# A change to a kernel

A Trainium2 kernel in Tile for eight cores. Each change is traced through the code before it is run; then its result is given, and at the end why.

## The inputs

From the reference program:

~~~python
kernel_name = 'mk_xattn_ffn_d2_seqx_r8_277810'
~~~

The reference program's inputs, by name, type and shape, before any split over the cores:

~~~text
x: bfloat16 [8, 128, 128]
ctx_768: bfloat16 [8, 77, 96]
L0_xattn_q_w: bfloat16 [128, 128]
L0_xattn_q_b: bfloat16 [128]
L0_xattn_kv_w: bfloat16 [96, 256]
L0_xattn_kv_b: bfloat16 [256]
L0_xattn_proj_w: bfloat16 [128, 128]
L0_xattn_proj_b: bfloat16 [128]
L0_ffn_norm_scale: bfloat16 [128]
L0_ffn_wg: bfloat16 [128, 16]
L0_ffn_bg: bfloat16 [16]
L0_ffn_w1: bfloat16 [16, 128, 256]
L0_ffn_b1: bfloat16 [16, 256]
L0_ffn_w2: bfloat16 [16, 128, 128]
L0_ffn_b2: bfloat16 [16, 128]
L1_xattn_Wq: bfloat16 [128, 1024]
L1_xattn_Wk: bfloat16 [96, 1024]
L1_xattn_Wv: bfloat16 [96, 1024]
L1_xattn_Wo: bfloat16 [1024, 128]
L1_xattn_bo: bfloat16 [128]
L1_ffn_Wr: bfloat16 [128, 8]
L1_ffn_br: bfloat16 [8]
L1_ffn_W1: bfloat16 [8, 128, 512]
L1_ffn_b1: bfloat16 [8, 512]
L1_ffn_W2: bfloat16 [8, 512, 128]
L1_ffn_b2: bfloat16 [8, 128]
~~~

## The kernel

This version passes the check below.

~~~python
import ml_dtypes
import numpy as np
from concourse import bass, mybir
BF = mybir.dt.bfloat16
F32 = mybir.dt.float32
AF = mybir.ActivationFunctionType
ALU = mybir.AluOpType
AX = mybir.AxisListType
NH = 16
NK = 77
HM = NH * NK
EPS = 1e-5
SILU7 = float(11.914 / (1.0 + np.exp(-11.914)))
GROUPS = [(0, 6), (6, 11), (11, 16)]
C16_HSEL = 0
C16_SELA = HM
C16_SELB = C16_SELA + 512
C16_HEX = C16_SELB + 512
C16_N = C16_HEX
def input_shard_spec():
    cores = ("core_a", "core_b", "hbm")
    return {"x": (cores, None, None), "ctx_768": (cores, None, None)}
def _consts():
    bf = ml_dtypes.bfloat16
    hst = np.zeros((128, 10, 16))
    for c in range(8):
        hst[:77, c, 2 * c] = 1
        hst[77:, c, 2 * c + 1] = 1
    for g in range(2):
        for c in range(4):
            hst[26 * c:26 * c + 26, 8 + g, 2 * (4 * g + c) + 1] = 1
    c128 = hst.reshape(128, 160)
    c16 = np.zeros((16, C16_N))
    for c in range(8):
        c16[2 * c, C16_HSEL + 128 * c:C16_HSEL + 128 * c + 77] = 1
        c16[2 * c + 1, C16_HSEL + 128 * c + 77:C16_HSEL + 128 * c + 128] = 1
        c16[2 * c + 1, C16_HSEL + 1024 + 26 * c:C16_HSEL + 1024 + 26 * c + 26] = 1
    for k in range(4):
        c16[k, C16_SELA + 128 * k:C16_SELA + 128 * k + 128] = 1
        c16[k, C16_SELB + 128 * k:C16_SELB + 128 * k + 128] = 1
    c16[4, C16_SELB:C16_SELB + 512] = 1
    return c128.astype(bf), c16.astype(bf)
def kernel(tc, ins, outs):
    nc = tc.nc
    PE, DVE, ACT, POOL, SP = nc.tensor, nc.vector, nc.scalar, nc.gpsimd, nc.sync
    c128_np, c16_np = _consts()
    c128_d = nc.inline_tensor(c128_np, name="c128")
    c16_d = nc.inline_tensor(c16_np, name="c16")
    EN = mybir.EngineType
    with (
        tc.sbuf_pool(name="cst", bufs=1) as cp,
        tc.sbuf_pool(name="wk", bufs=1) as wp,
        tc.psum_pool(name="ps", bufs=6) as pp,
        tc.psum_pool(name="acc", bufs=1) as accp,
        tc.psum_pool(name="wm", bufs=1) as wmp,
    ):
        def ps(shape, dt=F32):
            return pp.tile(shape, dt, name="ps", tag="ps")
        def acc():
            return accp.tile([128, 128], F32, name="acc", tag="acc")
        def ct(name, shape, dt=BF):
            return cp.tile(shape, dt, name=name)
        def wt(name, shape, dt=BF):
            return wp.tile(shape, dt, name=name)
        def load(eng, name, shape, src, dt=BF):
            t = ct(name, shape, dt)
            eng.dma_start(out=t[:], in_=src)
            return t
        def fill(eng, name, shape, value=0.0):
            t = ct(name, shape)
            flat = t[:]
            if len(shape) == 3:
                flat = flat.rearrange("p a b -> p (a b)")
            if eng is POOL:
                v = np.array([value, value], dtype=ml_dtypes.bfloat16).view(np.float32)[0]
                eng.memset(flat.bitcast(F32), float(v))
            else:
                eng.memset(flat, value)
            return t
        order = tc.manual_schedule(engines={EN.PE, EN.DVE, EN.Activation, EN.Pool, EN.SP})
        order.__enter__()
        identb = fill(POOL, "identb", [128, 128])
        ident = identb[:]
        POOL.affine_select(out=ident, in_=ident, compare_op=ALU.not_equal, fill=1.0, base=0, pattern=[[-1, 128]], channel_multiplier=1)
        EPS1 = EPS * EPS / (1.0 + EPS)
        lnst = {}
        for name in ("ln0", "ln1", "ln2", "ln3"):
            lnst[name] = ct(name + "_st", [128, 9], F32)
        one2 = float(np.array([1, 1], dtype=ml_dtypes.bfloat16).view(np.float32)[0])
        onec = ct("onec", [128, 1], F32)
        DVE.memset(onec[:], one2)
        zt = fill(DVE, "zt", [128, 512])
        kX = fill(DVE, "kX", [128, 2176])
        cZ = fill(DVE, "cZ", [128, 206])
        cL = fill(DVE, "cL", [97, 182])
        DVE.memset(cZ[96:97, 77:154], 1.0)
        DVE.memset(cL[96:97, 78:104], 1.0)
        kv9 = fill(DVE, "kv9", [97, 144])
        kv9v = kv9[:].rearrange("p (h x) -> p h x", x=9)
        DVE.memset(kv9v[96:97, :, 8:9], 1.0)
        for name in ("ln0", "ln1", "ln2", "ln3"):
            DVE.memset(lnst[name][:, 6:8], 0.0)
            DVE.memset(lnst[name][:, 8:9], 128 * (EPS1 if name == "ln1" else EPS))
        mhalf = ct("mhalf", [128, 1], F32)
        POOL.memset(mhalf[:], -0.5)
        czh = fill(POOL, "czh", [128, HM])
        nm0 = [fill(POOL, f"nm0{k}", [128, 128]) for k in range(2)]
        x_sb = load(SP, "x_sb", [128, 128], ins["x"][0, :, :])
        ctx_sb = load(SP, "ctx_sb", [NK, 96], ins["ctx_768"][0, :, :])
        kvw = ct("kvw", [97, 256])
        SP.dma_start(out=kvw[0:96, :], in_=ins["L0_xattn_kv_w"][:, :])
        SP.dma_start(out=kvw[96:97, :], in_=ins["L0_xattn_kv_b"][:].unsqueeze(0))
        ACT.preload_act_table(AF.Exp)
        ones = ct("ones", [128, 4096])
        onesf = ones[:].bitcast(F32)
        ACT.copy(onesf[:, 0:768], onec[:].to_broadcast([128, 768]))
        ACT.copy(onesf[:, 768:1280], onec[:].to_broadcast([128, 512]))
        qw = load(SP, "qw", [128, 128], ins["L0_xattn_q_w"][:, :])
        qbc = load(SP, "qbc", [128, 1], ins["L0_xattn_q_b"][:].unsqueeze(1))
        SP.dma_start(out=czh[0:16, :], in_=c16_d[:, 0:HM])
        c128 = load(SP, "c128_sb", [128, 160], c128_d[:, :])
        pw = load(SP, "pw", [128, 128], ins["L0_xattn_proj_w"][:, :])
        pbB = load(SP, "pbB", [128, 128], ins["L0_xattn_proj_b"][:].partition_broadcast(128))
        Wk = load(SP, "Wk", [96, 1024], ins["L1_xattn_Wk"][:, :])
        Wq = load(SP, "Wq", [128, 1024], ins["L1_xattn_Wq"][:, :])
        nsB = load(SP, "nsB", [128, 128], ins["L0_ffn_norm_scale"][:].partition_broadcast(128))
        wm = wmp.tile([128, 512], F32, name="wm")
        def warm(n, w=128):
            for _ in range(n):
                PE.matmul(wm[:, 0:w], zt[:, 0:128], zt[:, 0:w], start=True, stop=True)
        hst = c128[:].rearrange("p (b h) -> p b h", b=10)
        hsel = czh[:]
        identf = ct("identf", [128, 128], F32)
        A1 = ct("A1", [128, HM])
        def stats(src, name):
            st = lnst[name]
            DVE.bn_stats(st[:, 0:6], src)
            mv = wt(name + "_mv", [128, 2], F32)
            DVE.bn_aggr(mv[:], st[:])
            return mv
        def rstd(var, name):
            sc = wt(name + "_rs", [128, 1], F32)
            POOL.tensor_tensor(sc[:], var, mhalf[:], op=ALU.pow)
            return sc
        def center(out, src, mv):
            DVE.tensor_scalar(out, src, mv[:, 0:1], None, op0=ALU.subtract)
        def diag(sc, name):
            t = wt(name, [128, 128])
            DVE.tensor_scalar(t[:], ident, sc[:], None, op0=ALU.mult)
            return t
        def left_keys(K, KL, k):
            POOL.tensor_copy(
                KL[:, 104 * k:104 * k + 104].rearrange("p (c m) -> p c m", m=26),
                K[:, 616 * k:616 * k + 616].rearrange("p (c m) -> p c m", m=154)[:, :, 128:154],
            )
        warm(5, 512)
        mv0 = stats(x_sb[:], "ln0")
        sc0 = rstd(mv0[:, 1:2], "ln0")
        nsc = load(SP, "nsc", [128, 1], ins["L0_ffn_norm_scale"][:].unsqueeze(1))
        bgB = load(SP, "bgB", [128, 16], ins["L0_ffn_bg"][:].partition_broadcast(128))
        cz = fill(POOL, "cz", [128, C16_N - HM])
        POOL.memset(onesf[:, 1280:2048], one2)
        SP.dma_start(out=cz[0:16, :], in_=c16_d[:, HM:C16_N])
        b1rows = bass.AP(ins["L0_ffn_b1"], 0, [[2, 4], [1, 4090]])
        SP.dma_start(out=ones[0:4, 0:4090], in_=b1rows)
        w1 = load(SP, "w1", [128, 16, 256], ins["L0_ffn_w1"][:, :, :].rearrange("e h i -> h e i"))
        wg = load(SP, "wg", [128, 16], ins["L0_ffn_wg"][:, :])
        xn = wt("xn0", [128, 128])
        center(xn[:], x_sb[:], mv0)
        ct_ps = ps([96, NK], BF)
        PE.transpose(ct_ps[:], ctx_sb[:], ident[0:NK, 0:NK])
        warm(6)
        ACT.copy(cZ[0:96, 77:154], ct_ps[:])
        DVE.tensor_copy(
            kX[0:97, :].rearrange("p (h x) -> p h x", x=136)[:, :, 0:8],
            kvw[:, 0:128].rearrange("p (h d) -> p h d", d=8),
        )
        dg0 = diag(sc0, "dg0")
        ctxT1 = cZ[0:97, 77:154]
        winA = cZ[0:97, 77:205]
        winB = cZ[0:97, 0:128]
        K0 = ct("K0", [128, HM])
        def keys0(i, between=None):
            h0, h1 = GROUPS[i]
            t = ps([128, h1 - h0, NK])
            for h in range(h0, h1):
                if between and h == h0 + 2:
                    between()
                PE.matmul(t[:, h - h0, :], kX[:, 128 * h:128 * h + 128], cZ[:, 77:154], start=(h == h0), stop=(h == h1 - 1))
            ACT.copy(K0[:, h0 * NK:h1 * NK], t[:].rearrange("p h m -> p (h m)"))
        xt_ps = ps([128, 128])
        keys0(0, lambda: PE.matmul(xt_ps[:], xn[:], dg0[:], start=True, stop=True))
        xnT0 = wt("xnT0", [128, 128])
        DVE.tensor_copy(xnT0[:], xt_ps[:])
        DVE.tensor_copy(kv9v[:, :, 0:8], kvw[:, 128:256].rearrange("p (h d) -> p h d", d=8))
        q_ps = ps([128, 128])
        keys0(1, lambda: PE.matmul(q_ps[:], qw[:], xnT0[:], start=True, stop=True))
        qT = wt("qT", [128, 128])
        DVE.tensor_scalar(qT[:], q_ps[:], qbc[:], 8 ** -0.5, op0=ALU.add, op1=ALU.mult)
        keys0(2)
        DVE.tensor_copy(cL[0:96, 78:104], cZ[0:96, 128:154])
        sels = (cz[:, 0:512], cz[:, 512:1024])
        KL0 = ct("KL0", [128, 208])
        left_keys(K0, KL0, 0)
        left_keys(K0, KL0, 1)
        POOL.tensor_copy(identf[:], ident)
        xpb = wt("xpb", [128, 128], F32)
        POOL.tensor_add(xpb[:], x_sb[:], pbB[:])
        b2z = fill(POOL, "b2z", [128, 128])
        b2r = fill(POOL, "b2r", [128, 128])
        brow = fill(POOL, "brow", [128, 128])
        ohb = fill(POOL, "ohb", [128, 128])
        Z = fill(POOL, "Z", [128, 256])
        w2 = load(SP, "w2", [128, 16, 128], ins["L0_ffn_w2"][:, :, :].rearrange("e (q j) h -> (e q) j h", q=8))
        SP.dma_start(out=b2z[0:128:8, :], in_=ins["L0_ffn_b2"][:, :])
        Wv = load(SP, "Wv", [96, 1024], ins["L1_xattn_Wv"][:, :])
        boB = load(SP, "boB", [128, 128], ins["L1_xattn_bo"][:].partition_broadcast(128))
        Wo = load(SP, "Wo", [128, 8, 128], ins["L1_xattn_Wo"][:, :].rearrange("(c p) h -> p c h", p=128))
        wr = load(SP, "wr", [128, 8], ins["L1_ffn_Wr"][:, :])
        brB = load(SP, "brB", [128, 8], ins["L1_ffn_br"][:].partition_broadcast(128))
        b1e = load(SP, "b1e", [8, 512], ins["L1_ffn_b1"][:, :])
        SP.dma_start(out=b2r[0:8, :], in_=ins["L1_ffn_b2"][:, :])
        W2 = load(SP, "W2", [128, 8, 4, 128], ins["L1_ffn_W2"][:, :, :].rearrange("e (p c) h -> p e c h", c=4))
        W1 = load(SP, "W1", [128, 8, 512], ins["L1_ffn_W1"][:, :, :].rearrange("e h f -> h e f"))
        def attention_probs(lhs, rows, K, KL, nm, name, scale=None, after=None, between=None):
            so, sl = [None] * 2, [None] * 2
            def scores(i):
                s = ps([128, 4, NK])
                PE.matmul(s[:].rearrange("p h m -> p (h m)"), rows, K[:, 4 * i * NK:4 * (i + 1) * NK], start=True, stop=True)
                return s
            def rowmax(i, s):
                DVE.tensor_reduce(nm[i // 2][:, 4 * i:4 * i + 4], s[:], axis=AX.X, op=ALU.max, negate=True)
            def scores_t(k):
                sl[k] = ps([104, 128])
                PE.matmul(sl[k][:], KL[:, 104 * k:104 * k + 104], lhs, start=True, stop=False)
                so[k] = ps([128, 4, 128])
                for c in range(4):
                    o = 154 * (4 * k + c)
                    PE.matmul(so[k][:, c, :], K[:, o:o + 128], lhs, start=(c == 0), stop=False)
            def shift(k):
                if scale:
                    nt = (acc() if k == 0 else ps([128, 128]))[:]
                    PE.matmul(nt, nm[k][:], scale, start=True, stop=True)
                else:
                    nt = accp.tile([128, 128], BF, name="nt", tag="acc")[:]
                    PE.transpose(nt, nm[k][:], ident)
                nmT = wt(f"{name}_nmT{k}", [128, 128])
                (ACT.copy if k == 0 else DVE.tensor_copy)(nmT[:], nt)
                return nmT
            def probs(k, nmT):
                PE.matmul(sl[k][:], hsel[:, 1024 + 104 * k:1128 + 104 * k], nmT[:], start=False, stop=True)
                PTL = wt(f"{name}_PTL{k}", [104, 128])
                ACT.activation(PTL[:], sl[k][:], AF.Exp)
                for c in range(4):
                    o = 128 * (4 * k + c)
                    PE.matmul(so[k][:, c, :], hsel[:, o:o + 128], nmT[:], start=False, stop=(c == 3))
                PT = wt(f"{name}_PT{k}", [128, 4, 128])
                ACT.activation(PT[:], so[k][:], AF.Exp)
                return PT, PTL
            sc = [scores(i) for i in range(2)]
            if after:
                after()
            sc += [scores(i) for i in range(2, 4)]
            rowmax(0, sc[0])
            rowmax(1, sc[1])
            scores_t(0)
            n0 = shift(0)
            rowmax(2, sc[2])
            rowmax(3, sc[3])
            if not scale:
                between()
            scores_t(1)
            if scale:
                n1 = shift(1)
                pa = probs(0, n0)
                between()
            else:
                pa = probs(0, n0)
                n1 = shift(1)
            return pa, probs(1, n1)
        WqT = ct("WqT", [128, 8, 128])
        u0_ps = ps([128, 144])
        o0 = wt("o0", [128, 128])
        rc0 = wt("rc0", [128, NH], F32)
        def out0(k):
            PT, PTL = P0[k]
            for c in range(4):
                cc = 4 * k + c
                PE.matmul(u0_ps[:, 18 * cc:18 * cc + 18], PT[:, c, :], V0[:, 18 * cc:18 * cc + 18], start=(cc == 0), stop=False)
            uo = u0_ps[:].rearrange("p (g c a x) -> p g c a x", g=2, c=4, a=2)[:, k, :, 1, :]
            PE.matmul(uo, PTL[:], VL0[:, 36 * k:36 * k + 36], start=False, stop=(k == 1))
        VV = []
        def values0():
            v_ps = ps([128, 216])
            for a, win in enumerate((winA, winB)):
                PE.matmul(v_ps[:, 72 * a:72 * a + 72], win, kv9[:].rearrange("p (c a x) -> p a c x", a=2, x=9)[:, a], start=(a == 0), stop=False)
            vl = v_ps[0:104, 144:216].rearrange("p (g c x) -> p g c x", g=2, c=4)
            for c in range(4):
                PE.matmul(
                    vl[:, :, c, :], cL[:, 78 - 26 * c:182 - 26 * c],
                    kv9[:].rearrange("p (g c a x) -> p g c a x", g=2, c=4, a=2)[:, :, c, 1, :], start=False, stop=(c == 3),
                )
            V0 = ct("V0", [128, 144])
            DVE.tensor_copy(V0[:].rearrange("p (c a x) -> p a c x", a=2, x=9), v_ps[:, 0:144].rearrange("p (a c x) -> p a c x", a=2, x=9))
            VL0 = ct("VL0", [104, 72])
            DVE.tensor_copy(VL0[:], v_ps[0:104, 144:216])
            VV.extend((V0, VL0))
        P0 = attention_probs(qT[:], qT[:], K0, KL0, nm0, "a0", between=values0)
        V0, VL0 = VV
        ACT.preload_act_table(AF.Silu)
        out0(0)
        out0(1)
        wt_ps = ps([128, 8, 128], BF)
        for c in range(8):
            PE.transpose(wt_ps[:, c, :], Wq[:, c * 128:(c + 1) * 128], ident)
        ACT.copy(WqT[:], wt_ps[:])
        warm(4)
        u0v = u0_ps[:].rearrange("p (h x) -> p h x", x=9)
        DVE.reciprocal(rc0[:].unsqueeze(2), u0v[:, :, 8:9])
        DVE.tensor_tensor(
            o0[:].rearrange("p (h d) -> p h d", d=8), u0v[:, :, 0:8], rc0[:].unsqueeze(2).to_broadcast([128, NH, 8]), op=ALU.mult
        )
        Kx1 = fill(POOL, "Kx1", [128, 8 * 154])
        nm1 = [ct(f"nm1{k}", [128, 128], F32) for k in range(2)]
        for t in nm1:
            POOL.memset(t[:], 0.0)
        VL1 = fill(POOL, "VL1", [104, 8, 128])
        bgh = ct("bgh", [128, 16], F32)
        POOL.tensor_scalar(bgh[:], bgB[:], 0.5, 0.0, op0=ALU.mult, op1=ALU.add)
        nsf = ct("nsf", [128, 1], F32)
        POOL.tensor_scalar(nsf[:], nsc[:], (1.0 + EPS) ** -0.5, 0.0, op0=ALU.mult, op1=ALU.add)
        ot_ps = ps([128, 128], BF)
        PE.transpose(ot_ps[:], o0[:], ident)
        oT0 = wt("oT0", [128, 128])
        DVE.tensor_copy(oT0[:], ot_ps[:])
        pr = ps([128, 128])
        PE.matmul(pr[:], identf[:], xpb[:], start=True, stop=False)
        warm(2)
        PE.matmul(pr[:], oT0[:], pw[:], start=False, stop=True)
        mv1 = stats(pr[:], "ln1")
        x1 = wt("x1", [128, 128], F32)
        ACT.copy(x1[:], pr[:])
        Kx1v = Kx1[:].rearrange("p (c a m) -> p c a m", c=8, a=2)
        kk = []
        for (c0, c1) in ((0, 6), (6, 8)):
            t = ps([128, c1 - c0, NK])
            for c in range(c0, c1):
                PE.matmul(t[:, c - c0, :], Wk[:, c * 128:(c + 1) * 128], cZ[0:96, 77:154], start=(c == c0), stop=(c == c1 - 1))
            kk.append(t)
        def keys1(i):
            (c0, c1), t = ((0, 6), (6, 8))[i], kk[i]
            ACT.mul(Kx1v[0:64, c0:c1, 0, :], t[0:64, :, :], 0.125)
            ACT.mul(Kx1v[64:128, c0:c1, 1, :], t[64:128, :, :], 0.125)
        keys1(0)
        sc1 = rstd(mv1[:, 1:2], "ln1")
        wgf = ct("wgf", [128, 16], F32)
        POOL.tensor_scalar(wgf[:], wg[:], nsf[:], 0.5, op0=ALU.mult, op1=ALU.mult)
        xf = wt("xf1", [128, 128], F32)
        center(xf[:], x1[:], mv1)
        xb = wt("xb1", [128, 128])
        DVE.scalar_tensor_tensor(xb[:], x1[:], mv1[:, 0:1], nsB[:], op0=ALU.subtract, op1=ALU.mult)
        vl1 = wt("vl1", [128, 1], F32)
        DVE.tensor_scalar(vl1[:], mv1[:, 1:2], EPS - EPS1, None, op0=ALU.add)
        rsl = rstd(vl1[:], "ln1b")
        dg1 = wt("dg1", [128, 128])
        DVE.tensor_scalar(dg1[:], ident, sc1[:], (1.0 + EPS) ** -0.5, op0=ALU.mult, op1=ALU.mult)
        recs = [wt(f"rec{k}", [128, 8]) for k in range(2)]
        recb = [wt(f"recb{k}", [128, 8, 64]) for k in range(2)]
        w1v = w1[:].rearrange("h e (i j ab) -> h j ab (e i)", i=8, j=16)
        AB = {}
        def moe0_bias(g, ab):
            t = ps([128, 4, 128])
            o = 8 * g + ab
            PE.matmul(t[:].rearrange("p k t -> p (k t)"), ones[:, o:o + 32 * 127 + 1:32], sels[ab], start=True, stop=False)
            AB[g, ab] = t
        def moe0_mm(g, ab):
            if (g, ab) not in AB:
                moe0_bias(g, ab)
            t = AB[g, ab]
            for k in range(4):
                PE.matmul(t[:, k, :], w1v[:, 4 * g + k, ab, :], xT1[:], start=False, stop=(k == 3))
            return t
        xt1f_ps = wm[:, 0:128]
        xt1_ps = acc()
        for g, ab in ((0, 1), (0, 0), (1, 1)):
            moe0_bias(g, ab)
        PE.transpose(xt1f_ps, xf[:], identf[:])
        PE.matmul(xt1_ps[:], xb[:], dg1[:], start=True, stop=True)
        xT1f = wt("xT1f", [128, 128], F32)
        ACT.copy(xT1f[:], xt1f_ps)
        keys1(1)
        xT1 = wt("xT1", [128, 128])
        DVE.tensor_copy(xT1[:], xt1_ps[:])
        lg_ps = wm[:, 128:144]
        PE.matmul(lg_ps, xT1f[:], wgf[:], start=True, stop=True)
        def t0(n, g, dt=BF):
            return wt(f"{n}_{g}", [128, 4, 128], dt)
        def b_act(g, t):
            r = t0("br", g)
            ACT.copy(r[:], t[:])
            return r
        def u_act(g, t):
            u = t0("ur", g)
            ACT.activation(u[:], t[:], AF.Silu, scale=1.702)
            return u
        def u_min(g, r):
            u = t0("u", g)
            DVE.tensor_scalar(u[:], r[:], SILU7, 1.0 / 1.702, op0=ALU.min, op1=ALU.mult)
            return u
        def clip(g, r):
            b = t0("b", g)
            DVE.tensor_scalar(b[:], r[:], 8.0, -6.0, op0=ALU.min, op1=ALU.max)
            return b
        def mul(eng, n, g, p, q):
            o = t0(n, g)
            eng.tensor_tensor(o[:], p, q, op=ALU.mult)
            return o
        def w2mm(g, pG):
            for k in range(4):
                j = 4 * g + k
                PE.matmul(y0[:], pG[:, k, :], w2[:, j, :], start=False, stop=(j == 15))
        A, B = [None] * 4, [None] * 4
        lg = wt("lg0", [128, 16], F32)
        DVE.scalar_tensor_tensor(lg[:], lg_ps, sc1[:], bgh[:], op0=ALU.mult, op1=ALU.add)
        m8 = wt("m8", [128, 8], F32)
        DVE.max(m8[:], lg[:])
        ge = wt("ge", [128, 16, 8])
        th = wt("th", [128, 16], F32)
        top = wt("top", [128, 16], F32)
        DVE.tensor_scalar(top[:], lg[:], m8[:, 3:4], None, op0=ALU.is_ge)
        ACT.activation(th[:], lg[:], AF.Tanh, bias=m8[:, 0:1], scale=-1.0)
        A[0] = moe0_mm(0, 0)
        ur0 = u_act(0, A[0])
        B[0] = moe0_mm(0, 1)
        B[1] = moe0_mm(1, 1)
        br1 = b_act(1, B[1])
        A[1] = moe0_mm(1, 0)
        ur1 = u_act(1, A[1])
        B[2] = moe0_mm(2, 1)
        rd = wt("rd", [128, 16], F32)
        dn = wt("dn", [128, 16], F32)
        x1l = wt("x1l", [128, 128], F32)
        POOL.tensor_scalar(x1l[:], x1[:], mv1[:, 0:1], rsl[:], op0=ALU.subtract, op1=ALU.mult)
        POOL.tensor_add(x1l[:], x1l[:], x1[:])
        b0 = t0("b", 0)
        DVE.tensor_scalar(b0[:, 0:2, :], B[0][:, 0:2, :], 8.0, -6.0, op0=ALU.min, op1=ALU.max)
        DVE.tensor_scalar(dn[:], th[:], 1.0, None, op0=ALU.add)
        DVE.tensor_scalar(b0[:, 2:4, :], B[0][:, 2:4, :], 8.0, -6.0, op0=ALU.min, op1=ALU.max)
        DVE.reciprocal(rd[:], dn[:])
        u0 = u_min(0, ur0)
        DVE.scalar_tensor_tensor(
            ge[:], rd[:].unsqueeze(2).to_broadcast([128, 16, 8]), 0.5, top[:].unsqueeze(2).to_broadcast([128, 16, 8]), op0=ALU.subtract, op1=ALU.mult
        )
        G_ps = wm[:, 256:384]
        PE.matmul(G_ps, ge[:].rearrange("p e q -> p (e q)"), ident, start=True, stop=True)
        G = wt("G", [128, 128])
        ACT.copy(G[:], G_ps)
        br2 = b_act(2, B[2])
        Gb = G[:].unsqueeze(1).to_broadcast([128, 4, 128])
        q0 = mul(DVE, "q", 0, u0[:], b0[:])
        g0 = mul(POOL, "pG", 0, q0[:], Gb)
        B[3] = moe0_mm(3, 1)
        br3 = b_act(3, B[3])
        A[2] = moe0_mm(2, 0)
        ur2 = u_act(2, A[2])
        A[3] = moe0_mm(3, 0)
        ur3 = u_act(3, A[3])
        b1 = clip(1, br1)
        u1 = u_min(1, ur1)
        gs = wt("gs0", [128, 1], F32)
        DVE.reduce_sum(gs[:], ge[:, :, 0], axis=AX.X)
        q1 = mul(DVE, "q", 1, u1[:], b1[:])
        g1 = mul(POOL, "pG", 1, q1[:], Gb)
        b2 = clip(2, br2)
        h2 = mul(DVE, "q", 2, b2[:], Gb)
        b3 = clip(3, br3)
        u2 = u_min(2, ur2)
        h3 = mul(DVE, "q", 3, b3[:], Gb)
        u3 = u_min(3, ur3)
        g2 = t0("pG", 2)
        DVE.tensor_tensor(g2[:, 0:3, :], u2[:, 0:3, :], h2[:, 0:3, :], op=ALU.mult)
        POOL.tensor_tensor(g2[:, 3:4, :], u2[:, 3:4, :], h2[:, 3:4, :], op=ALU.mult)
        g3 = mul(DVE, "pG", 3, u3[:], h3[:])
        y0 = acc()
        PE.matmul(y0[:], G[:], b2z[:], start=True, stop=False)
        grs = wt("grs0", [128, 1], F32)
        DVE.reciprocal(grs[:], gs[:])
        bt_ps = ps([128, 4, 8], BF)
        b1ev = b1e[:].rearrange("e (p c) -> e c p", c=4)
        for c in range(4):
            PE.transpose(bt_ps[:, c, :], b1ev[:, c, :], ident[0:8, 0:8])
        b1p = ct("b1p", [128, 8, 4])
        ACT.copy(b1p[:].rearrange("p e c -> p c e"), bt_ps[:])
        ACT.preload_act_table(AF.Exp)
        w2mm(0, g0)
        b1rows = bass.AP(ins["L1_ffn_b1"], 0, [[1, 4], [1, 4093]])
        SP.dma_start(out=ones[0:4, 0:4093], in_=b1rows)
        Zv = Z[:, 0:128].rearrange("p (e c i) -> p e c i", c=4, i=8)
        POOL.tensor_scalar(Zv[:, 1:4:2], b1p[:, 5:8:2, :].unsqueeze(3).to_broadcast([128, 2, 4, 8]), 0.0, -1.0, op0=ALU.max, op1=ALU.mult)
        POOL.tensor_scalar(Zv[:, 0:4:2], b1p[:, 4:8:2, :].unsqueeze(3).to_broadcast([128, 2, 4, 8]), 0.0, 0.0, op0=ALU.min, op1=ALU.add)
        for e in (4, 6):
            POOL.tensor_copy(Zv[:, e - 4, :, e], b1p[:, e, :])
        for e in (5, 7):
            POOL.memset(Zv[:, e - 4, :, e], 0.0)
        at = []
        def keys1_mm(c0, c1):
            t = ps([128, c1 - c0, 154])
            for c in range(c0, c1):
                PE.matmul(t[:, c - c0, :], WqT[:, c, :], Kx1[:, 154 * c:154 * c + 154], start=(c == c0), stop=(c == c1 - 1))
            at.append((c0, c1, t))
        keys1_mm(0, 3)
        keys1_mm(3, 6)
        w2mm(1, g1)
        keys1_mm(6, 8)
        w2mm(2, g2)
        w2mm(3, g3)
        V1 = ct("V1", [128, 8, 128])
        Wvv = Wv[:].rearrange("p (c a d) -> p a c d", a=2, d=64)
        vt = []
        for k in range(2):
            t = ps([128, 2, 4, 64])
            for a, win in enumerate((winA, winB)):
                PE.matmul(t[:, a].rearrange("p c d -> p (c d)"), win[0:96, :], Wvv[:, a, 4 * k:4 * k + 4, :], start=(a == 0), stop=(a == 1))
            vt.append(t)
        vl_ps = ps([104, 2, 4, 64])
        for c in range(4):
            PE.matmul(vl_ps[:, :, c, :], cL[0:96, 78 - 26 * c:182 - 26 * c], Wvv[:, 1, c:8:4, :], start=(c == 0), stop=(c == 3))
        for c0, c1, t in at:
            ACT.copy(A1[:, c0 * 154:c1 * 154], t[:].rearrange("p c m -> p (c m)"))
        for k in range(2):
            ACT.copy(V1[:, 4 * k:4 * k + 4, :].rearrange("p c (a d) -> p a c d", a=2), vt[k][:])
        ACT.copy(VL1[:, :, 64:128], vl_ps[:].rearrange("p g c d -> p (g c) d"))
        x2 = wt("x2", [128, 128], F32)
        DVE.scalar_tensor_tensor(x2[:], y0[:], grs[:], x1l[:], op0=ALU.mult, op1=ALU.add)
        mv2 = stats(x2[:], "ln2")
        sc2 = rstd(mv2[:, 1:2], "ln2")
        KL1 = ct("KL1", [128, 208])
        for k in range(2):
            left_keys(A1, KL1, k)
        x2b = wt("x2b", [128, 128], F32)
        POOL.tensor_add(x2b[:], x2[:], boB[:])
        brow_ps = wm[:, 128:256]
        ZC = [(e, c) for e in range(4, 8) for c in range(4)]
        def brow_mm(i0, i1):
            if i0 == 0:
                PE.matmul(brow_ps, ident, b2r[:], start=True, stop=False)
            for e, c in ZC[i0:i1]:
                PE.matmul(brow_ps, Z[:, 32 * e - 128 + 8 * c:32 * e + 8 * c], W2[:, e, c, :], start=False, stop=(e == 7 and c == 3))
        brow_mm(0, 6)
        xn2 = wt("xn2", [128, 128])
        center(xn2[:], x2[:], mv2)
        xr2_ps = ps([128, 128], BF)
        PE.transpose(xr2_ps[:], xn2[:], ident)
        brow_mm(6, 9)
        xR2 = wt("xR2", [128, 128])
        DVE.tensor_copy(xR2[:], xr2_ps[:])
        dg2 = diag(sc2, "dg2")
        dgf2 = wt("dgf2", [128, 128], F32)
        POOL.tensor_copy(dgf2[:], dg2[:])
        def scaled_tokens():
            xt2_ps = ps([128, 128])
            PE.matmul(xt2_ps[:], xn2[:], dg2[:], start=True, stop=True)
            ACT.copy(xT2[:], xt2_ps[:])
        xT2 = wt("xT2", [128, 128])
        nb1 = ct("nb1", [128, 8, 4])
        POOL.tensor_scalar(nb1[:], b1p[:], -1.0, 0.0, op0=ALU.mult, op1=ALU.add)
        wrf = ct("wrf", [128, 8], F32)
        POOL.tensor_copy(wrf[:], wr[:])
        rr, uu, us = [], [], []
        def finish_heads(k):
            oT = wt(f"oT1_{k}", [128, 4, 128])
            for c0, c1 in ((0, 2), (2, 4)):
                DVE.tensor_tensor(oT[:, c0:c1, :], rr[k][:, c0:c1, :], us[k][:, c0:c1, :], op=ALU.mult)
            for c in range(4):
                PE.matmul(ao[:], oT[:, c, :], Wo[:, 4 * k + c, :], start=False, stop=(k == 1 and c == 3))
        def head_sums(k, PT, PTL):
            sm = ps([128, 8])
            PE.matmul(sm[:], PTL[:], hst[0:104, 8 + k, 8 * k:8 * k + 8], start=True, stop=False)
            for c in range(4):
                PE.matmul(sm[:], PT[:, c, :], hst[:, 4 * k + c, 8 * k:8 * k + 8], start=False, stop=(c == 3))
            with nc.allow_low_precision(reason="softmax normalizer"):
                DVE.reciprocal(recs[k][:], sm[:])
            DVE.tensor_copy(recb[k][:], recs[k][:].unsqueeze(2).to_broadcast([128, 8, 64]))
        def head_out(k, PT, PTL, c0, c1):
            if c0 == 0:
                uu.append(ps([128, 4, 128]))
            for c in range(c0, c1):
                PE.matmul(uu[k][:, c, :], V1[:, 4 * k + c, :], PT[:, c, :], start=(c == 0), stop=False)
                PE.matmul(uu[k][:, c, :], VL1[:, 4 * k + c, :], PTL[:], start=False, stop=(c == 3))
            if c1 == 4:
                us.append(wt(f"us{k}", [128, 4, 128]))
                for h0, h1 in ((0, 2), (2, 4)):
                    ACT.copy(us[k][:, h0:h1, :], uu[k][:, h0:h1, :])
        def head_scale(k):
            rr.append(ps([128, 4, 128]))
            for c in range(4):
                PE.matmul(rr[k][:, c, :], recb[k][:, 2 * c:2 * c + 2, :].rearrange("p a d -> p (a d)"), ident, start=(c == 0), stop=(c == 3))
        keep1 = attention_probs(xT2[:], xR2[:], A1, KL1, nm1, "a1", dgf2[:], scaled_tokens, lambda: brow_mm(9, 12))
        brow_mm(12, 16)
        head_sums(0, *keep1[0])
        head_out(0, *keep1[0], 0, 4)
        head_sums(1, *keep1[1])
        head_out(1, *keep1[1], 0, 2)
        head_scale(0)
        head_out(1, *keep1[1], 2, 4)
        head_scale(1)
        ACT.copy(brow[0:8, :], brow_ps[0:8, :])
        def moe1_bias(e, h):
            PE.matmul(h[:].rearrange("p c t -> p (c t)"), ones[:, 512 * e:512 * e + 509:4], sels[0], start=True, stop=False)
            return h
        h = [None] * 8
        r = [None] * 8
        xt3_ps = ps([128, 128])
        h[1] = moe1_bias(1, ps([128, 4, 128]))
        ao = acc()
        PE.matmul(ao[:], identf[:], x2b[:], start=True, stop=False)
        finish_heads(0)
        h[3] = moe1_bias(3, ps([128, 4, 128]))
        finish_heads(1)
        mv3 = stats(ao[:], "ln3")
        x3 = wt("x3", [128, 128], F32)
        ACT.copy(x3[:], ao[:])
        sc3 = rstd(mv3[:, 1:2], "ln3")
        for e in (2, 5, 7):
            h[e] = moe1_bias(e, ps([128, 4, 128]))
        h[0] = moe1_bias(0, accp.tile([128, 4, 128], F32, name="h0", tag="acc"))
        xf3 = wt("xf3", [128, 128], F32)
        center(xf3[:], x3[:], mv3)
        xb3 = wt("xb3", [128, 128])
        center(xb3[:], x3[:], mv3)
        dg3 = diag(sc3, "dg3")
        xt3f_ps = wm[:, 0:128]
        PE.transpose(xt3f_ps, xf3[:], identf[:])
        PE.matmul(xt3_ps[:], xb3[:], dg3[:], start=True, stop=True)
        xT3f = wt("xT3f", [128, 128], F32)
        DVE.tensor_copy(xT3f[:], xt3f_ps)
        xT3 = wt("xT3", [128, 128])
        ACT.copy(xT3[:], xt3_ps[:])
        W1v = W1[:].rearrange("h e (p c) -> h e c p", c=4)
        def moe1_h(e, c0=0, c1=4):
            first = h[e] is None
            if first:
                h[e] = ps([128, 4, 128])
            for c in range(c0, c1):
                PE.matmul(h[e][:, c, :], W1v[:, e, c, :], xT3[:] if e < 4 else xM[:, e - 4, :], start=first and c == 0, stop=(c == 3))
        def moe1_r(e):
            r[e] = wt(f"r_{e}", [128, 4, 128])
            if e == 2:
                DVE.tensor_scalar(r[e][:], h[e][:], 0.0, None, op0=ALU.max)
            elif e in (4, 6):
                DVE.tensor_tensor(r[e][:], h[e][:], nb1[:, e, :].unsqueeze(2).to_broadcast([128, 4, 128]), op=ALU.max)
            else:
                ACT.activation(r[e][:], h[e][:], AF.Relu)
        def moe1_y(e, out, start, stop):
            for c in range(4):
                PE.matmul(out, r[e][:, c, :], W2[:, e, c, :], start=start and c == 0, stop=stop and c == 3)
        lr_ps = wm[:, 256:264]
        PE.matmul(lr_ps, xT3f[:], wrf[:], start=True, stop=True)
        lr = wt("lr", [128, 8], F32)
        DVE.scalar_tensor_tensor(lr[:], lr_ps, sc3[:], brB[:], op0=ALU.mult, op1=ALU.add)
        moe1_h(1)
        moe1_r(1)
        moe1_h(3)
        moe1_r(3)
        moe1_h(2)
        moe1_h(0, 0, 2)
        nmx1 = wt("nmx1", [128, 1], F32)
        DVE.tensor_reduce(nmx1[:], lr[:], axis=AX.X, op=ALU.max, negate=True)
        DVE.tensor_scalar(ohb[:, 0:8], lr[:], nmx1[:], 0.0, op0=ALU.add, op1=ALU.is_ge)
        oT = ps([128, 4, 128])
        for e in range(4, 8):
            PE.matmul(oT[:, e - 4, :], ohb[:, e:e + 1].to_broadcast([128, 128]), ident, start=(e == 4), stop=(e == 7))
        moe1_h(0, 2, 4)
        moe1_r(0)
        moe1_r(2)
        xM = wt("xM", [128, 4, 128])
        DVE.tensor_tensor(xM[:], oT[:], xT3[:].unsqueeze(1).to_broadcast([128, 4, 128]), op=ALU.mult)
        oh = wt("oh", [128, 8], F32)
        POOL.tensor_copy(oh[:], ohb[:, 0:8])
        D = {}
        for e in (2, 0):
            D[e] = wt(f"D{e}", [128, 128])
            POOL.tensor_scalar(D[e][:], ident, oh[:, e:e + 1], 0.0, op0=ALU.mult, op1=ALU.add)
        ex1 = wt("ex1", [128, 8], F32)
        gsum = wt("gsum1", [128, 1], F32)
        ACT.activation(ex1[:], lr[:], AF.Exp, bias=nmx1[:], accum_out=gsum[:])
        gate = wt("gate1", [128, 1], F32)
        DVE.reciprocal(gate[:], gsum[:])
        goh = wt("goh", [128, 8], F32)
        DVE.tensor_scalar(goh[:], ohb[:, 0:8], gate[:], None, op0=ALU.mult)
        yA, yB = ps([128, 2, 128]), ps([128, 2, 128])
        ohT = wt("ohT", [128, 128])
        ohT_ps = wm[:, 384:512]
        yb = wt("yb", [128, 2, 128])
        xs = [x3]
        def add_own(e, y):
            t = wt(f"xs{e}", [128, 128], F32)
            DVE.scalar_tensor_tensor(t[:], y, goh[:, e:e + 1], xs[-1][:], op0=ALU.mult, op1=ALU.add)
            xs.append(t)
        moe1_y(1, yA[:, 0, :], True, False)
        moe1_y(3, yA[:, 1, :], False, True)
        add_own(1, yA[:, 0, :])
        PE.matmul(ohT_ps, ohb[:], ident, start=True, stop=True)
        ACT.copy(ohT[:], ohT_ps)
        moe1_y(2, yB[:, 0, :], True, False)
        moe1_y(0, yB[:, 1, :], False, True)
        ACT.copy(yb[:], yB[:])
        for e in (5, 4, 7, 6):
            moe1_h(e)
            moe1_r(e)
        add_own(3, yA[:, 1, :])
        fin = wm[:, 0:128]
        PE.matmul(fin, ohT[:], brow[:], start=True, stop=False)
        moe1_y(5, fin, False, False)
        moe1_y(4, fin, False, False)
        for n, e in enumerate((2, 0)):
            PE.matmul(fin, D[e][:], yb[:, n, :], start=False, stop=False)
        moe1_y(7, fin, False, False)
        moe1_y(6, fin, False, True)
        mine = wt("mine", [128, 128])
        DVE.scalar_tensor_tensor(mine[:], fin, gate[:], xs[-1][:], op0=ALU.mult, op1=ALU.add)
        order.__exit__(None, None, None)
        every = wt("every", [128, 8, 128])
        with tc.collective(replica_groups=[list(range(8))], shared_outs=[every[:]], sems=1) as cc:
            (recv,) = cc.sems
            cc.remote_dma_broadcast_einops(every[:], mine[:], remote_sem=recv, repeat="R (a b) f -> S (R a) b f", sizes={"b": 8})
            cc.wait_inc(recv, 16, acquire=[every[:]])
        SP.dma_start(out=outs[0][:, :, :].rearrange("r (a b) f -> (r a) (b f)", b=8), in_=every[:].rearrange("p b f -> p (b f)"))
~~~

## The check

Each version is built for the chip and then run in the instruction-level simulator with its race detector on. The run must end, and the outputs must be finite and agree with the reference within bounds. A version can fail by a data race, a semaphore race, a deadlock, NaN or inf, wrong values, a read of memory that it has not written, or a refusal by the build. The simulator fills memory that was never written with NaN and refuses most reads of bytes that still belong to an earlier tile. Tile gives a tile its slot at its first write; tiles of one tag take their slots in the order in which the code first writes them, while other ready work may be reordered; a deadlock over slots is found when the kernel is built.

## Change 1, to the kernel above

~~~diff
--- before.py
+++ after.py
@@ -365,7 +365,6 @@
         dg1 = wt("dg1", [128, 128])
         DVE.tensor_scalar(dg1[:], ident, sc1[:], (1.0 + EPS) ** -0.5, op0=ALU.mult, op1=ALU.mult)
         recs = [wt(f"rec{k}", [128, 8]) for k in range(2)]
-        recb = [wt(f"recb{k}", [128, 8, 64]) for k in range(2)]
         w1v = w1[:].rearrange("h e (i j ab) -> h j ab (e i)", i=8, j=16)
         AB = {}
         def moe0_bias(g, ab):
@@ -580,7 +579,6 @@
                 PE.matmul(sm[:], PT[:, c, :], hst[:, 4 * k + c, 8 * k:8 * k + 8], start=False, stop=(c == 3))
             with nc.allow_low_precision(reason="softmax normalizer"):
                 DVE.reciprocal(recs[k][:], sm[:])
-            DVE.tensor_copy(recb[k][:], recs[k][:].unsqueeze(2).to_broadcast([128, 8, 64]))
         def head_out(k, PT, PTL, c0, c1):
             if c0 == 0:
                 uu.append(ps([128, 4, 128]))
@@ -594,7 +592,7 @@
         def head_scale(k):
             rr.append(ps([128, 4, 128]))
             for c in range(4):
-                PE.matmul(rr[k][:, c, :], recb[k][:, 2 * c:2 * c + 2, :].rearrange("p a d -> p (a d)"), ident, start=(c == 0), stop=(c == 3))
+                PE.matmul(rr[k][:, c, :], recs[k][:, 2 * c:2 * c + 2].unsqueeze(2).to_broadcast([128, 2, 64]), ident, start=(c == 0), stop=(c == 3))
         keep1 = attention_probs(xT2[:], xR2[:], A1, KL1, nm1, "a1", dgf2[:], scaled_tokens, lambda: brow_mm(9, 12))
         brow_mm(12, 16)
         head_sums(0, *keep1[0])
~~~

### Trace

1. The diff, hunk by hunk.
 - Hunk 1 removes the two tiles `recb0` and `recb1`, [128, 8, 64] bf16 in pool `wk`, default tags.
 - Hunk 2 removes the `DVE.tensor_copy` that fills `recb[k]` from `recs[k]` broadcast 64 times.
 - Hunk 3 makes the first operand of the `head_scale` matmul a broadcast view `recs[k][:, 2 * c:2 * c + 2].unsqueeze(2).to_broadcast([128, 2, 64])` in place of a flattened slice of `recb[k]`.

2. Are any uses of `recb` left? The original names it at the list, in `head_sums`, and in `head_scale`. All three are changed. `recs = [wt(f"rec{k}", [128, 8]) for k in range(2)]` stays, with bf16 as the default dtype of `wt`. No NameError follows, and `wk` shrinks by 2 x 1024 bytes per partition.

3. Values. Before: `recb[k][p, h, d] = recs[k][p, h]`, and the slice for c flattened gives column a*64+d equal to `recs[k][p, 2c+a]`. After: the view indexes [p, a, d] with steps 1 for a and 0 for d, so in iteration order column a*64+d is again `recs[k][p, 2c+a]`. For c=0 columns 0..63 are head 0 and 64..127 head 1; for c=3 they are heads 6 and 7. The removed copy was bf16 to bf16, so no rounding changes. The product with `ident` gives out[m, t] = sum over p of stationary[p, m] * ident[p, t] = rec[t, 2c + m//64], as before.

4. Shape of the operand. The stationary operand is now three-dimensional, [128, 2, 64], with 128 free elements, while the output `rr[k][:, c, :]` is [128, 128] and the moving operand [128, 128]. Does the builder take a stationary of more than one free dimension? The same kernel has `w1v[:, 4 * g + k, ab, :]`, whose (e i) grouping over strides 256 and 32 merges into one step, so that is no witness. Stationary multi-dimension uses: in `values0` the three-dimensional operand `kv9...[:, a]` is moving, and its output there is a flat 72 columns `v_ps[:, 72 * a:72 * a + 72]`. That shows a flat output with a multi-dimension moving operand, not a stationary one. In the PE transpose `b1ev[:, c, :]` the free dims are one strided dimension. So a [128, 2, 64] stationary has no twin in the printed lines.

5. Zero step on a stationary operand. `ohb[:, e:e + 1].to_broadcast([128, 128])` is the first operand of a matmul with `ident`, so a stationary with step 0 over 128 columns is built and computed in the passing code. Its dtype is bf16 as well. The new view adds one outer dimension of step 1, count 2. The Trainium skill's SBUF page says an operand is one start address with step/count pairs up to four dimensions, with partitions from dim 0; here dim 0 steps one row and later dims stay inside the row of 8 elements. Highest element: 2*3+1 = 7, in range.

6. Fast weight load. The TensorE page of the Trainium skill gives a column step range from -1,023 to 1,024 elements for it, with chunks of 32 columns; step 0 lies in that range, and a chunk of 32 never crosses the 64-column head boundary. Does a chunk step of 32*0 misplace the second head? The page does not say how multi-dimension weights are chunked; the simulator executes the access pattern as written, and nothing printed indicates a refusal.

7. Alignment. bf16 at column 2c starts at byte 4c, a multiple of 2.

8. Ordering. Writer is `DVE.reciprocal(recs[k][:], sm[:])`; reader is now PE. Tile tracks the read-after-write across engines. `head_sums(0)` and `head_sums(1)` are traced before `head_scale(0)`. `recs[0]` and `recs[1]` have separate tags, each written once. The manual schedule keeps program order per engine; the wait on DVE moves earlier, from the copy to the reciprocal. No cycle appears: the reciprocal waits on `sm` matmuls, all earlier on PE.

9. Slots. `ps` with six bufs: `sm` is now released by the reciprocal as before, since the copy read only `recs`. `uu` and `rr` keep the same first-write order and readers, so slot waits are unchanged.

10. DVE neighbours. The reciprocal of k=0 is now followed by that of k=1, then the `finish_heads` multiplies; these use no `recs`. The low-precision permit still wraps the reciprocal.

11. Forecast. The riskiest new access is the three-dimensional step-0 stationary view; the `ohb` broadcast shows the zero step is taken, and the pattern fits the operand form. Residual doubt is a build check on the stationary's dimensions. A pass is expected.

Verdict before the run: it passes the check (chance of passing: 84 in 100).

### Result

The version was refused by the build.

~~~text
AssertionError: matmul: the stationary operand (lhsT) lowers to [[8, 128], [1, 2], [0, 64]], which must be a [K, M] pattern with exactly one free dimension (got 3 dims including the partition dim); slice or rearrange lhsT so its free dims merge (the compiler back end: "RHS AP can only have one free dimension")
~~~

## Trying a fix

The message says that the stationary operand of a matmul lowers to [[8, 128], [1, 2], [0, 64]]: 128 partitions of a row of 8, two heads at step 1, 64 repeats at step 0. The steps 1 and 0 cannot merge into the one free dimension that a stationary may have. The line is hunk 3's `recs[k][:, 2 * c:2 * c + 2].unsqueeze(2).to_broadcast([128, 2, 64])`; before, `recb[k]` held the repeats, so its slice merged to 128 columns. A repair can use one head per stationary, a single step-0 dimension as in the `ohb` matmul, with head `2 * c + a` landing on output partitions 64a to 64a+63. Splitting the matmul in `head_scale` supplies that without restoring `recb` or its copy. No other stationary was changed.

~~~diff
--- before.py
+++ after.py
@@ -592,6 +592,7 @@
         def head_scale(k):
             rr.append(ps([128, 4, 128]))
-            for c in range(4):
-                PE.matmul(rr[k][:, c, :], recs[k][:, 2 * c:2 * c + 2].unsqueeze(2).to_broadcast([128, 2, 64]), ident, start=(c == 0), stop=(c == 3))
+            for a in range(2):
+                for c in range(4):
+                    PE.matmul(rr[k][64 * a:64 * a + 64, c, :], recs[k][:, 2 * c + a:2 * c + a + 1].to_broadcast([128, 64]), ident, start=(c == 0), stop=(c == 3))
         keep1 = attention_probs(xT2[:], xR2[:], A1, KL1, nm1, "a1", dgf2[:], scaled_tokens, lambda: brow_mm(9, 12))
         brow_mm(12, 16)
~~~

Each stationary now has the single free dimension [0, 64], and the eight matmuls cover all 128 partitions by 512 columns of `rr[k]`. The start at c = 0 clears only the quadrants written, so each half opens its own region and the first half is complete before the second begins. The new risk is an output of 64 partitions starting at partition 64, which no printed matmul has; 64 is a legal column-tile start, so a pass is likely. Chance of passing: 86 in 100.

The patched version passed the check.

The run confirms that one-head stationaries pass the build and that outputs on partitions 64 to 127 give values within bounds; the patched version was not run on a chip. The patch cures the fault and keeps the whole change: no `recb`, no copy. It gives up the full-width stationary, so each `head_scale` call issues eight matmuls where it had four.

## Why change 1 failed

Without `perf_mode=DoubleRow`, as here, the build requires a matmul's stationary operand to have exactly one free dimension after merging; the rule comes from the message. Two free dimensions merge only when the outer step equals the inner step times the inner count, and here 0 * 64 = 0 is not 1. Before the change, `rearrange("p a d -> p (a d)")` on stored repeats had steps 64 and 1, and 64 = 1 * 64 merges.

The trace in hindsight. Step 4 stopped short. It asked the right question and found that the operand "has no twin in the printed lines", yet left it open. Step 5 then used the SBUF page's start address with step/count pairs as if four dimensions were allowed for every operand; that form does not say each matmul operand may use them all. The `ohb[:, e:e + 1].to_broadcast([128, 128])` witness proves only a zero step in a single free dimension.

The printed code gave the contrast: the stationary operands either are flat, merge to one step, as `w1v[:, 4 * g + k, ab, :]` does (256 = 32 * 8), or are one strided dimension, while the moving `kv9` operands keep several. The merge test would have shown the odd one out.

Step 6 went wrong in leaning on "the simulator executes the access pattern as written": this operand is refused by the build and does not reach the simulator. Step 11 named this doubt as residual but forecast a pass; its "the pattern fits the operand form" is false for a stationary operand, which may have only one free dimension. Steps 3 and 8 hold: the patched version still reads `recs` directly on PE after the reciprocal, and its values and ordering passed.

To carry over. When a change gives a matmul's stationary operand a new view, broadcast or not, compute whether its free dimensions merge into one step; a zero-step inner dimension under a stepped outer one does not, even where a single zero-step dimension is accepted.
